# A change to a kernel

A Trainium2 kernel in Tile for eight cores. Each change is traced through the code before it is run; then its result is given, and at the end why.

## The inputs

From the reference program:

~~~python
kernel_name = 'mk_seq_postln_d1_jaxref_r8_38e36b'
~~~

The reference program's inputs, by name, type and shape, before any split over the cores:

~~~text
L0_attn_x: bfloat16 [32, 256, 128]
L0_attn_in_proj_w: bfloat16 [512, 128]
L0_attn_in_proj_b: bfloat16 [512]
L0_attn_conv_w: bfloat16 [256, 1, 4]
L0_attn_conv_b: bfloat16 [256]
L0_attn_A_log: bfloat16 [256, 16]
L0_attn_B_param: bfloat16 [256, 16]
L0_attn_C_param: bfloat16 [256, 16]
L0_attn_log_dt: bfloat16 [256]
L0_attn_out_proj_w: bfloat16 [128, 256]
L0_attn_out_proj_b: bfloat16 [128]
L0_ffn_shared_w1: bfloat16 [256, 128]
L0_ffn_shared_w2: bfloat16 [128, 256]
L0_ffn_expert_w1: bfloat16 [8, 256, 128]
L0_ffn_expert_w2: bfloat16 [8, 128, 256]
L0_ffn_router_w: bfloat16 [8, 128]
L0_ffn_ln_gamma: bfloat16 [128]
L0_ffn_ln_beta: bfloat16 [128]
~~~

## The kernel

This version passes the check below.

~~~python
import concourse.bass as bass
from concourse import mybir
from concourse.libnrt import PhysicalAddress, get_dma_mask_from_physical, logical_to_physical_core_id
from concourse.masks import make_identity
BF = mybir.dt.bfloat16
F32 = mybir.dt.float32
ALU = mybir.AluOpType
ACTF = mybir.ActivationFunctionType
AX = mybir.AxisListType.X
PSUM = bass.MemoryType.PSUM
SHARD = ("core_a", "core_b", "hbm")
EPS = 1e-5
def input_shard_spec():
    return {
        "L0_attn_x": (SHARD, None, None),
        "L0_attn_A_log": (SHARD, None),
        "L0_attn_B_param": (SHARD, None),
        "L0_attn_C_param": (SHARD, None),
        "L0_attn_log_dt": (SHARD,),
        "L0_ffn_expert_w1": (SHARD, None, None),
        "L0_ffn_expert_w2": (SHARD, None, None),
    }
def kernel(tc, ins, outs):
    nc = tc.nc
    with (
        tc.sbuf_pool(name="cst", bufs=1) as cp,
        tc.sbuf_pool(name="wk", bufs=2) as wk,
        tc.tile_pool(name="psz", bufs=3, space=PSUM) as psz,
        tc.tile_pool(name="psa", bufs=2, space=PSUM) as psa,
        tc.tile_pool(name="psm", bufs=2, space=PSUM) as psm,
        tc.manual_schedule(),
        nc.allow_non_contiguous_dma(reason="small parameter vectors, toeplitz reads"),
    ):
        _body(tc, nc, ins, outs[0], cp, wk, psz, psa, psm)
def _body(tc, nc, ins, out, cp, wk, psz, psa, psm):
    A = {k.replace("L0_attn_", "").replace("L0_ffn_", ""): v for k, v in ins.items()}
    def sb(shape, dt, name):
        return cp.tile(shape, dt, name=name)
    EWall = sb([128, 8, 4, 128], BF, "EWall")
    U = [sb([128, 1024], BF, f"U{c}") for c in range(2)]
    Yr = [sb([128, 4, 256], BF, f"Yr{i}") for i in range(2)]
    OUTg = [sb([128, 8, 2, 128], BF, f"OUTg{b}") for b in range(4)]
    kpar = sb([4, 4, 128], BF, "kpar")
    ldt = sb([4, 8], BF, "ldt")
    xs = sb([128, 4, 2, 128], BF, "xs")
    wx = sb([128, 2, 2, 128], BF, "wx")
    cw = sb([128, 2, 4], BF, "cw")
    cb = sb([128, 2], BF, "cb")
    ib = sb([128, 2], BF, "ib")
    ibr = sb([1, 256], BF, "ibr")
    gb = sb([128, 2], BF, "gb")
    wq = sb([128, 2, 4, 128], BF, "wq")
    opw = sb([128, 256], BF, "opw")
    rw = sb([8, 128], BF, "rw")
    bo = sb([128, 128], BF, "bo")
    ipw = A["in_proj_w"]
    warm = sb([128, 512], BF, "warm")
    ident = sb([128, 128], BF, "ident")
    tau = sb([128, 256], F32, "tau")
    xT = sb([128, 4, 259], BF, "xT")
    ones1 = sb([1, 1], BF, "ones1")
    tau2 = sb([128, 64], F32, "tau2")
    kmask = sb([128, 4, 2], F32, "kmask")
    hm2 = sb([128, 2], F32, "hm2")
    tri = sb([128, 64], BF, "tri")
    onesm = sb([128, 128], BF, "onesm")
    mhalf = sb([128, 8], F32, "mhalf")
    vidx = sb([128, 4, 8], F32, "vidx")
    chunks = [(0, 2), (2, 1), (3, 1)]
    hc = sb([128, 8, 128], BF, "hc")
    gbf = sb([128, 2], F32, "gbf")
    mv = sb([128, 8], F32, "mv")
    s = sb([128, 8], F32, "s")
    s1 = sb([128, 8], F32, "s1")
    C = [dict() for _ in chunks]
    H = [dict(), dict()]
    ph = {}
    def evac(b):
        nc.scalar.copy(hc[:, 2 * b:2 * b + 2].rearrange("p t d -> p (t d)"), prv[b][:])
    E1 = EPS * EPS / (1 + EPS)
    def stats(b):
        for t in range(2):
            sq = wk.tile([128, 128], BF, name="sq", tag="sq")
            p = hc[:, 2 * b + t, :]
            nc.vector.tensor_tensor_reduce(sq[:], p, p, 1.0 / 128, E1, ALU.mult, ALU.add, mv[:, 2 * b + t:2 * b + t + 1])
    def spow(b, nb):
        r = slice(2 * b, 2 * b + 2 * nb)
        nc.gpsimd.tensor_tensor(s[:, r], mv[:, r], mhalf[:, 0:2 * nb], ALU.pow)
    def s1pow(h):
        r = slice(4 * h, 4 * h + 4)
        nc.gpsimd.tensor_scalar(s1[:, r], mv[:, r], EPS - E1, None, ALU.add)
        nc.gpsimd.tensor_tensor(s1[:, r], s1[:, r], mhalf[:, 0:4], ALU.pow)
    dgs = {}
    def ln1_dg(b):
        for t in (2 * b, 2 * b + 1):
            dgs[t] = wk.tile([128, 128], BF, name="dg", tag="dg", bufs=8)
            nc.vector.tensor_scalar(dgs[t][:], ident[:], s[:, t:t + 1], None, ALU.mult)
    def ln1_mm(b):
        ph[b] = psm.tile([128, 2, 128], F32, name="ph", tag="m")
        for i in range(2):
            nc.tensor.matmul(ph[b][:, i, :], hc[:, 2 * b + i, :], dgs[2 * b + i][:], start=True, stop=True)
    hT = [sb([128, 512], BF, f"hT{h}") for h in range(2)]
    def ln1_hT(b, eng):
        dst = hT[b // 2][:, 256 * (b % 2):256 * (b % 2) + 256]
        src = ph[b][:].rearrange("p t k -> p (t k)")
        if eng == "act":
            nc.scalar.activation(dst, src, ACTF.Identity, bias=gbf[:, 1:2], scale=gbf[:, 0:1])
        else:
            nc.vector.tensor_scalar(dst, src, gbf[:, 0:1], gbf[:, 1:2], ALU.mult, ALU.add)
    def logits(h):
        d = H[h]
        d["pl"] = psm.tile([128, 4, 8], F32, name="pl", tag="m")
        for t in range(4):
            nc.tensor.matmul(d["pl"][:, t, :], hT[h][:, t * 128:(t + 1) * 128], rwT[:], start=True, stop=True)
    def route_a(h):
        d = H[h]
        lm = sb([128, 4], F32, f"lm{h}")
        nc.vector.tensor_reduce(lm[:], d["pl"][:], AX, ALU.max)
        nc.vector.tensor_tensor(dl[:, 4 * h:4 * h + 4], d["pl"][:], lm[:].unsqueeze(2).broadcast_to([128, 4, 8]), ALU.subtract)
    def route_b(h):
        d = H[h]
        vv = sb([128, 4, 8], F32, f"vv{h}")
        d["v"] = sb([128, 4], BF, f"v{h}")
        nc.vector.scalar_tensor_tensor(vv[:], dl[:, 4 * h:4 * h + 4], 0.0, vidx[:], ALU.is_ge, ALU.mult)
        nc.vector.tensor_reduce(d["v"][:], vv[:], AX, ALU.max)
    def spread_mm(h):
        d = H[h]
        if h == 0:
            d["pv"] = [psa.tile([128, 256], F32, name="pv", tag="r", bufs=2), psz.tile([128, 256], F32, name="pv", tag="z")]
        else:
            d["pv"] = [psm.tile([128, 256], F32, name="pv", tag="m") for _ in range(2)]
        for t in range(4):
            nc.tensor.matmul(d["pv"][t // 2][:, (t % 2) * 128:(t % 2) * 128 + 128],
                             d["v"][:, t:t + 1].broadcast_to([128, 128]), ident[:], start=True, stop=True)
    vb = [sb([128, 512], BF, f"vb{h}") for h in range(2)]
    def spread(h):
        nc.vector.tensor_copy(vb[h][:, 0:256], H[h]["pv"][0][:])
        nc.scalar.copy(vb[h][:, 256:512], H[h]["pv"][1][:])
    gs = sb([128, 8], F32, "gs")
    ge = sb([128, 8], F32, "ge")
    xg = sb([128, 8], F32, "xg")
    dl = sb([128, 8, 8], F32, "dl")
    th = sb([128, 8, 8], F32, "th")
    den = sb([128, 8, 8], F32, "den")
    x1g = sb([128, 8, 128], BF, "x1g")
    sx = sb([128, 8, 128], BF, "sx")
    def gate_a():
        nc.scalar.activation(th[:], dl[:], ACTF.Tanh, scale=-0.5)
        nc.gpsimd.tensor_scalar(den[:], th[:], 1.0, None, ALU.add)
        nc.gpsimd.tensor_scalar(th[:], th[:], -1.0, 1.0, ALU.mult, ALU.add)
    def gate_b():
        nc.vector.reciprocal(den[:], den[:])
        nc.gpsimd.tensor_tensor(th[:], th[:], den[:], ALU.mult)
    def gate_c():
        nc.vector.tensor_reduce(gs[:], th[:], AX, ALU.add)
        nc.gpsimd.tensor_tensor(xg[:], gs[:], s1[:], ALU.mult)
        for t in range(8):
            nc.gpsimd.tensor_scalar(x1g[:, t, :], hc[:, t, :], xg[:, t:t + 1], None, ALU.mult)
            if t == 3:
                nc.gpsimd.tensor_tensor(ge[:], gs[:], gs[:], ALU.mult)
                nc.gpsimd.tensor_scalar(ge[:], ge[:], EPS, None, ALU.mult)
    def mix(h, ts):
        for t in ts:
            nc.vector.scalar_tensor_tensor(sx[:, 4 * h + t, :], H[h]["pS"][:, t, :], gs[:, 4 * h + t:4 * h + t + 1],
                                           x1g[:, 4 * h + t, :], ALU.mult, ALU.add)
    def mix_mm(c):
        b0, nb = chunks[c]
        nc.tensor.matmul(C[c]["pR"][:].rearrange("p t k -> p (t k)"), ident[:],
                         sx[:, 2 * b0:2 * b0 + 2 * nb].rearrange("p t k -> p (t k)"), start=False, stop=False)
    def final_z(c):
        d = C[c]
        n = 2 * chunks[c][1]
        d["zf"] = sb([128, n, 128], BF, f"zf{c}")
        for t in range(0, n, 2):
            nc.scalar.copy(d["zf"][:, t:t + 2], d["pR"][:, t:t + 2])
    def final_a(c):
        d = C[c]
        b0, nb = chunks[c]
        n = 2 * nb
        v2 = sb([128, n], F32, f"v2{c}")
        zf = d["zf"]
        d["rs"] = sb([128, n], F32, f"rs{c}")
        d["OUT"] = sb([128, n, 128], BF, f"OUT{c}")
        for t in range(n):
            sq = wk.tile([128, 128], BF, name="sq", tag="sq")
            nc.vector.tensor_tensor_reduce(sq[:], zf[:, t, :], zf[:, t, :], 1.0 / 128,
                                           ge[:, 2 * b0 + t:2 * b0 + t + 1], ALU.mult, ALU.add, v2[:, t:t + 1])
        nc.gpsimd.tensor_tensor(d["rs"][:], v2[:], mhalf[:, 0:n], ALU.pow)
    def final_b(c, t, eng):
        d = C[c]
        if eng == "act":
            nc.scalar.mul(d["OUT"][:, t, :], d["zf"][:, t, :], d["rs"][:, t:t + 1])
        else:
            nc.vector.tensor_scalar(d["OUT"][:, t, :], d["zf"][:, t, :], d["rs"][:, t:t + 1], None, ALU.mult)
    ov = out.rearrange("(r b) (p t) d -> b p r (t d)", b=4, t=2)
    def send(c, i):
        b = chunks[c][0] + i
        src = C[c]["OUT"][:, 2 * i:2 * i + 2].rearrange("p t d -> p (t d)")
        got = OUTg[b][:].rearrange("p r t d -> p r (t d)")
        for arm in tc.SwitchCoreId([mybir.EngineType.Pool]):
            rank = arm.logical % 8
            phys = [logical_to_physical_core_id(arm.logical - rank + r, arm.node_id_4) for r in range(8)]
            if rank:
                to = PhysicalAddress.from_phys(phys[0], node_id=arm.node_id_4)
                co.remote_dma(got[:, rank], src, remote_sem=co.sems[b], pid=to.pnc, routing_id=to.rid,
                              dma_engine_mask=get_dma_mask_from_physical(arm.pa.phys, phys[0]))
            else:
                if b == 0:
                    co.wait_entry_barrier(synchronizes=[OUTg[0][:]])
                inc = sum(bin(get_dma_mask_from_physical(phys[r], phys[0])).count("1") for r in range(1, 8))
                co.wait_inc(co.sems[b], inc, acquire=[OUTg[b][:]])
        nc.sync.dma_start(out=ov[b][:, 0], in_=src)
        nc.sync.dma_start(out=ov[b][:, 1:8], in_=got[:, 1:8])
    if True:
        nc.vector.memset(warm[:], 0.0)
        nc.sync.dma_start(out=xs[:].rearrange("p b t d -> p b (t d)"),
                          in_=A["x"].rearrange("b (p t) d -> p b (t d)", t=2))
        nc.gpsimd.dma_start(out=ldt[:], in_=A["log_dt"].rearrange("(h g r) -> g r h", h=2, g=4))
        def kload(eng, i, name):
            src = A[name].rearrange("(h g r) n -> g r h n", h=2, g=4)
            eng.dma_start(out=kpar[:, i, :].rearrange("g (r h n) -> g r h n", r=4, h=2), in_=src)
        kload(nc.scalar, 0, "A_log")
        nc.scalar.dma_start(out=cw[:].rearrange("p c t -> p (c t)"),
                            in_=A["conv_w"].rearrange("(p c) o t -> p (c o t)", c=2))
        nc.sync.dma_start(out=wx[:, 0].rearrange("p c k -> p (c k)"),
                            in_=ipw[0:256, :].rearrange("(p c) k -> p (c k)", c=2))
        make_identity(nc, ident[:])
        nc.gpsimd.iota(tau[:], [[1, 256]], base=0, channel_multiplier=0, allow_small_or_imprecise_dtypes=True)
        nc.gpsimd.iota(tau2[:], [[1, 64]], base=-63, channel_multiplier=0, allow_small_or_imprecise_dtypes=True)
        nc.gpsimd.memset(xT[:, :, 0:3], 0.0)
        cctx = tc.collective(replica_groups=[list(range(8))], sems=5,
                             shared_outs=[EWall[:], U[0][:], U[1][:], Yr[0][:], Yr[1][:]])
        with cctx as cc:
            kload(nc.sync, 1, "B_param")
            kload(nc.sync, 2, "C_param")
            nc.gpsimd.dma_start(out=ib[:], in_=A["in_proj_b"][0:256].rearrange("(p c) -> p c", c=2))
            nc.gpsimd.dma_start(out=cb[:], in_=A["conv_b"].rearrange("(p c) -> p c", c=2))
            nc.gpsimd.memset(kmask[:], 1.0)
            nc.gpsimd.affine_select(out=kmask[:], in_=kmask[:], pattern=[[-32, 4], [-16, 2]], base=0,
                                    channel_multiplier=1, compare_op=ALU.is_ge, fill=0.0)
            nc.gpsimd.affine_select(out=kmask[:], in_=kmask[:], pattern=[[32, 4], [16, 2]], base=15,
                                    channel_multiplier=-1, compare_op=ALU.is_ge, fill=0.0)
            nc.vector.tensor_copy(kpar[:, 3, :].rearrange("g (c n) -> g c n", n=16),
                                  ldt[:].unsqueeze(2).broadcast_to([4, 8, 16]))
            diag = sb([128, 2, 4, 128], BF, "diag")
            for ct, eng in ((0, nc.vector), (1, nc.gpsimd)):
                eng.tensor_tensor(diag[:, ct], ident[:].unsqueeze(1).broadcast_to([128, 4, 128]),
                                  cw[:, ct, :].unsqueeze(2).broadcast_to([128, 4, 128]), ALU.mult)
            cwf = sb([128, 2, 4], F32, "cwf")
            bu = sb([128, 2], F32, "bu")
            pc = sb([128, 2, 3], F32, "pc")
            nc.gpsimd.tensor_tensor(cwf[:], cw[:], ib[:].unsqueeze(2).broadcast_to([128, 2, 4]), ALU.mult)
            nc.gpsimd.tensor_copy(pc[:, :, 2:3], cwf[:, :, 0:1])
            nc.gpsimd.tensor_tensor(pc[:, :, 1:2], cwf[:, :, 0:1], cwf[:, :, 1:2], ALU.add)
            nc.gpsimd.tensor_tensor(pc[:, :, 0:1], pc[:, :, 1:2], cwf[:, :, 2:3], ALU.add)
            nc.gpsimd.tensor_tensor(bu[:], pc[:, :, 0], cwf[:, :, 3], ALU.add)
            nc.gpsimd.tensor_tensor(bu[:], bu[:], cb[:], ALU.add)
            nc.gpsimd.memset(tri[:], 1.0)
            for h in range(2):
                nc.gpsimd.affine_select(out=tri[64 * h:64 * h + 64], in_=tri[64 * h:64 * h + 64], pattern=[[1, 64]],
                                        base=-63, channel_multiplier=1, compare_op=ALU.is_ge, fill=0.0)
            nc.gpsimd.memset(ones1[:], 1.0)
            nc.gpsimd.memset(onesm[:], 1.0 / 128)
            nc.gpsimd.memset(mhalf[:], -0.5)
            opb = sb([128, 8, 4, 8], BF, "opb")
            ibp = sb([1, 8, 4, 8], BF, "ibp")
            nc.sync.dma_start(out=wx[:, 1], in_=ipw[256:512, :].rearrange("(c p) k -> p c k", c=2))
            nc.sync.dma_start(out=ibr[:], in_=A["in_proj_b"][256:512].rearrange("(o d) -> o d", o=1))
            for o, (n1, n2) in enumerate((("expert_w1", "expert_w2"), ("shared_w1", "shared_w2"))):
                w1 = A[n1]
                w2 = A[n2]
                if o == 0:
                    w1 = w1.rearrange("e f d -> (e f) d")
                    w2 = w2.rearrange("e f d -> (e f) d")
                nc.sync.dma_start(out=wq[:, o, 0:2, :], in_=w1.rearrange("(h p) d -> p h d", h=2))
                nc.sync.dma_start(out=wq[:, o, 2:4, :].rearrange("p h d -> p (h d)"), in_=w2[:, :])
                if o == 0:
                    nc.sync.dma_start(out=opw[:], in_=A["out_proj_w"][:, :])
            nc.sync.dma_start(out=rw[:], in_=A["router_w"][:, :])
            nc.sync.dma_start(out=bo[:], in_=A["out_proj_b"].rearrange("(o d) -> o d", o=1).broadcast_to([128, 128]))
            nc.sync.dma_start(out=gb[:, 0:1], in_=A["ln_gamma"].rearrange("(p o) -> p o", o=1))
            nc.sync.dma_start(out=gb[:, 1:2], in_=A["ln_beta"].rearrange("(p o) -> p o", o=1))
            def warmup(n):
                pwm = psa.tile([128, 512], F32, name="pwm", tag="r", bufs=2)
                for _ in range(n):
                    nc.tensor.matmul(pwm[:], warm[:, 0:128], warm[:], start=True, stop=True)
            warmup(6)
            kp2 = psm.tile([128, 4, 4], BF, name="kp2", tag="m")
            for i in (0, 3):
                nc.tensor.transpose(kp2[:, i, :], kpar[:, i, :], ident[0:4, 0:4])
            rate = sb([128, 4], F32, "rate")
            edt = sb([128, 4], F32, "edt")
            wgt = sb([128, 4], F32, "wgt")
            kps = sb([128, 4, 4], F32, "kps")
            nc.vector.tensor_copy(kps[:, 0::3, :], kp2[:, 0::3, :])
            nc.vector.tensor_tensor(rate[:], kps[:, 0, :], kps[:, 3, :], ALU.add)
            nc.scalar.activation(rate[:], rate[:], ACTF.Exp)
            nc.scalar.activation(edt[:], kps[:, 3, :], ACTF.Exp)
            kE = sb([128, 4, 256], BF, "kE")
            kF = sb([128, 4, 64], F32, "kF")
            WT = sb([128, 2, 4, 128], BF, "WT")
            W2T = sb([128, 8, 4, 8], BF, "W2T")
            pws = {}
            def wtap(ct):
                pws[ct] = psm.tile([128, 4, 128], F32, name="pw", tag="m")
                nc.tensor.matmul(pws[ct][:], wx[:, 0, ct, :], diag[:, ct], start=True, stop=True)
            def xtrans(bp):
                px = psz.tile([128, 2, 2, 128], BF, name="px", tag="z")
                for b in range(2):
                    for tt in range(2):
                        nc.tensor.transpose(px[:, b, tt, :], xs[:, 2 * bp + b, tt, :], ident[:])
                return lambda: nc.vector.tensor_copy(
                    xT[:, 2 * bp:2 * bp + 2, 3:259].rearrange("k b (p t) -> k b p t", t=2),
                    px[:].rearrange("k b t p -> k b p t"))
            xT01 = xtrans(0)
            xT23 = xtrans(1)
            nc.vector.tensor_tensor(kF[:], rate[:].unsqueeze(2).broadcast_to([128, 4, 64]),
                                    tau2[:].unsqueeze(1).broadcast_to([128, 4, 64]), ALU.mult)
            for g in range(4):
                nc.scalar.activation(kE[:, g, :], tau[:], ACTF.Exp, scale=rate[:, g:g + 1])
                if g == 0:
                    nc.scalar.activation(kF[:], kF[:], ACTF.Exp)
            xT01()
            kp3 = psm.tile([128, 2, 4], BF, name="kp3", tag="m")
            for i in (1, 2):
                nc.tensor.transpose(kp3[:, i - 1, :], kpar[:, i, :], ident[0:4, 0:4])
            warmup(1)
            wtap(0)
            nc.vector.tensor_copy(WT[:, 0], pws[0][:])
            warmup(1)
            nc.vector.tensor_reduce(hm2[:], kmask[:].rearrange("p r h -> p h r"), AX, ALU.add)
            nc.vector.tensor_tensor(wgt[:], edt[:], kp3[:, 0, :], ALU.mult)
            nc.vector.tensor_tensor(wgt[:], wgt[:], kp3[:, 1, :], ALU.mult)
            wm = sb([128, 4, 2], F32, "wm")
            nc.vector.tensor_tensor(wm[:], wgt[:].unsqueeze(2).broadcast_to([128, 4, 2]),
                                    hm2[:].unsqueeze(1).broadcast_to([128, 4, 2]), ALU.mult)
            klhs = sb([128, 4, 2, 64], BF, "klhs")
            nc.vector.tensor_tensor(klhs[:], kF[:].unsqueeze(2).broadcast_to([128, 4, 2, 64]),
                                    wm[:].unsqueeze(3).broadcast_to([128, 4, 2, 64]), ALU.mult)
            xT23()
            wtap(1)
            nc.scalar.copy(WT[:, 1], pws[1][:])
            sc = sb([128, 2, 3], F32, "sc")
            hs = sb([128, 2, 3], F32, "hs")
            nhs = sb([128, 2, 3], F32, "nhs")
            EW = sb([128, 2, 4, 128], BF, "EW")
            qa = [sb([128, 4, 128], BF, f"qa{o}") for o in range(2)]
            qb = [sb([128, 4, 128], BF, f"qb{o}") for o in range(2)]
            def quant1(o):
                nc.vector.tensor_reduce(sc[:, o, 0:2], wq[:, o, 0:2, :], AX, ALU.add, apply_absolute_value=True)
                nc.vector.tensor_reduce(sc[:, o, 2:3], wq[:, o, 2:4, :].rearrange("p h d -> p (h d)"), AX, ALU.add,
                                        apply_absolute_value=True)
            def quant2(o):
                nc.vector.tensor_scalar(sc[:, o, 0:2], sc[:, o, 0:2], 1.0 / 128, EPS, ALU.mult, ALU.max)
                nc.vector.tensor_scalar(sc[:, o, 2:3], sc[:, o, 2:3], 1.0 / 256, EPS, ALU.mult, ALU.max)
                nc.vector.tensor_scalar(hs[:, o], sc[:, o], 0.5, None, ALU.mult)
                nc.vector.tensor_scalar(nhs[:, o], sc[:, o], -0.5, None, ALU.mult)
            def quant3(o, j):
                lo, hi = ((0, 1), (1, 2), (2, 4))[j]
                nc.vector.tensor_scalar(qa[o][:, lo:hi, :], wq[:, o, lo:hi, :], hs[:, o, j:j + 1], sc[:, o, j:j + 1],
                                        ALU.is_gt, ALU.mult)
                (nc.vector if o else nc.gpsimd).tensor_scalar(qb[o][:, lo:hi, :], wq[:, o, lo:hi, :], nhs[:, o, j:j + 1], sc[:, o, j:j + 1],
                                        ALU.is_lt, ALU.mult)
            def quant4(o):
                nc.vector.tensor_tensor(qa[o][:], qa[o][:], qb[o][:], ALU.subtract)
            cen = sb([128, 128], BF, "cen")
            nc.gpsimd.tensor_tensor(cen[:], ident[:], onesm[:], ALU.subtract)
            def quant_t(o):
                pe = psm.tile([128, 4, 128], F32, name="pe", tag="m")
                for j in range(4):
                    nc.tensor.matmul(pe[:, j, :], qa[o][:, j, :], ident[:] if j < 2 else cen[:], start=True, stop=True)
                nc.scalar.copy(EW[:, o], pe[:])
            u = [sb([128, 4, 256], BF, f"u{c}") for c in range(2)]
            T = [sb([128, 8, 256], BF, f"T{q}") for q in range(2)]
            pTs = {}
            def kmm(q):
                for rg in range(4):
                    pool, tag = ((psa, "r"), (psm, "m"))[rg // 2]
                    pT = pTs[q, rg] = pool.tile([128, 2, 256], F32, name="pT", tag=tag, bufs=2)
                    for ii in range(2):
                        g = 2 * q + ii
                        nc.tensor.matmul(pT[:, ii, :], klhs[32 * rg:32 * rg + 32, g].rearrange("p h s -> p (h s)"),
                                         kE[32 * rg:32 * rg + 32, g, :], start=True, stop=True, tile_position=(32 * rg, 0))
            def kev(q, rg, eng):
                if eng == "act":
                    nc.scalar.copy(T[q][:, rg::4, :], pTs[q, rg][:])
                else:
                    nc.vector.tensor_copy(T[q][:, rg::4, :], pTs[q, rg][:])
            def kmaskT(q):
                nc.gpsimd.tensor_tensor(T[q][:, :, 0:64], T[q][:, :, 0:64], tri[:].unsqueeze(1).broadcast_to([128, 8, 64]),
                                        ALU.mult)
            def upart(ct, bp):
                pu = psz.tile([128, 2, 256], F32, name="pu", tag="z")
                for k in range(4):
                    nc.tensor.matmul(pu[:], WT[:, ct, k, :], xT[:, bp * 2:bp * 2 + 2, k:k + 256], start=(k == 0),
                                     stop=(k == 3))
                nc.vector.tensor_tensor(pu[:, :, 0:3], pu[:, :, 0:3], pc[:, ct, :].unsqueeze(1).broadcast_to([128, 2, 3]),
                                        ALU.subtract)
                nc.scalar.activation(u[ct][:, bp * 2:bp * 2 + 2, ::-1], pu[:], ACTF.Silu, bias=bu[:, ct:ct + 1])
            def usend(ct):
                return cc.remote_dma_broadcast_einops(
                    U[ct][:], u[ct][:].rearrange("p b t -> p (b t)"),
                    remote_sem=cc.sems[ct], rearrange="R (S a) f -> S (R a) f", sizes={"a": 16})
            nc.gpsimd.tensor_copy(ibp[:], ibr[:].rearrange("o (r i j) -> o i j r", r=8, i=8))
            upart(0, 0)
            kmm(0)
            kev(0, 0, "dve")
            kev(0, 1, "act")
            upart(0, 1)
            uinc = [usend(0)]
            kev(0, 2, "dve")
            kev(0, 3, "act")
            upart(1, 0)
            kmm(1)
            kev(1, 0, "dve")
            upart(1, 1)
            uinc.append(usend(1))
            kmaskT(0)
            kev(1, 1, "act")
            kev(1, 2, "dve")
            kev(1, 3, "act")
            kmaskT(1)
            nc.gpsimd.tensor_copy(opb[:], opw[:].rearrange("o (r i j) -> o i j r", r=8, i=8))
            pw2 = psm.tile([128, 2, 128], BF, name="pw2", tag="m")
            for ct in range(2):
                nc.tensor.transpose(pw2[:, ct, :], wx[:, 1, ct, :], ident[:])
            nc.vector.tensor_copy(W2T[:].rearrange("k i j r -> k r i j"),
                                  pw2[:].rearrange("k c (r i j) -> k (c r) i j", r=4, i=8))
            nc.gpsimd.iota(vidx[:], [[0, 4], [-1, 8]], base=8, channel_multiplier=0, allow_small_or_imprecise_dtypes=True)
            ibp4 = sb([1, 8, 4, 32], BF, "ibp4")
            nc.vector.tensor_copy(ibp4[:], ibp[:].rearrange("o i j r -> o i (j r)").unsqueeze(2).broadcast_to([1, 8, 4, 32]))
            pb2 = psm.tile([128, 8], F32, name="pb2", tag="m")
            for i in range(8):
                nc.tensor.matmul(pb2[:, i:i + 1], ibp4[:, i].rearrange("o b q -> o (b q)"), ones1[:], start=True, stop=True)
            b2 = sb([128, 8], F32, "b2")
            nc.vector.tensor_copy(b2[:], pb2[:])
            gate2 = [sb([128, 2, 2, 256], BF, f"gate2{i}") for i in range(2)]
            def gates(q, h, pool, tag):
                pg = pool.tile([128, 2, 256], F32, name="pg", tag=tag)
                for ii in range(2):
                    i = 4 * h + 2 * q + ii
                    for b in range(4):
                        nc.tensor.matmul(pg[32 * b:32 * b + 32, ii, :], W2T[:, i].rearrange("k j r -> k (j r)"),
                                         xT[:, b, 3:259], start=True, stop=True, tile_position=(0, 32 * b))
                for ii in range(2):
                    i = 4 * h + 2 * q + ii
                    nc.scalar.activation(gate2[q][:, h, ii], pg[:, ii], ACTF.Silu, bias=b2[:, i:i + 1])
            opb4 = sb([128, 8, 4, 32], BF, "opb4")
            def opb_spread():
                nc.vector.tensor_copy(opb4[:], opb[:].rearrange("o i j r -> o i (j r)").unsqueeze(2).broadcast_to([128, 8, 4, 32]))
            UT = [sb([128, 4, 8, 4, 8], BF, f"UT{c}") for c in range(2)]
            idh = ident[:].rearrange("p (r h a) -> p h r a", r=8, h=2)
            idm = sb([128, 2, 64], BF, "idm")
            nc.vector.tensor_copy(idm[:].rearrange("p h (r a) -> p h r a", r=8), idh)
            def utrans(ct, kk):
                pt = psa.tile([128, 2, 4, 64], F32, name="pt", tag="r", bufs=2)
                for k2 in range(2):
                    k = 2 * kk + k2
                    for b in range(4):
                        s0 = b * 256 + (3 - k) * 64
                        for h in range(2):
                            nc.tensor.matmul(pt[64 * h:64 * h + 64, k2, b, :], U[ct][:, s0:s0 + 64], idm[:, h],
                                             start=True, stop=True, tile_position=(0, 64 * h))
                dst = UT[ct][:, 2 * kk:2 * kk + 2].rearrange("s k a b r -> s k b r a")
                src = pt[:].rearrange("s k b (r a) -> s k b r a", r=8)
                for k2 in range(2):
                    if kk == 0 or ct == 0:
                        nc.vector.tensor_copy(dst[:, k2], src[:, k2])
                    else:
                        nc.scalar.copy(dst[:, k2], src[:, k2])
            opT = sb([128, 8, 128], BF, "opT")
            def opw_t(h):
                po = psm.tile([128, 4, 128], F32, name="po", tag="m")
                for i in range(4):
                    nc.tensor.matmul(po[:, i, :], opb4[:, 4 * h + i].rearrange("o b q -> o (b q)"), cen[:], start=True,
                                     stop=True)
                nc.scalar.copy(opT[:, 4 * h:4 * h + 4], po[:])
            Ys = [sb([128, 2, 2, 256], BF, f"Ys{i}") for i in range(2)]
            yinc = []
            pY = {}
            def conv(ct, q):
                for h in range(2):
                    if (q, h) not in pY:
                        if (q, h) == (1, 1):
                            pY[q, h] = psa.tile([128, 2, 256], F32, name="pY", tag="s", bufs=1)
                        else:
                            pY[q, h] = psz.tile([128, 2, 256], F32, name="pY", tag="z")
                for ii in range(2):
                    for k in range(4):
                        for j in (ct, ct + 2):
                            for h in range(2):
                                ap = 2 * (2 * q + ii) + j // 2
                                nc.tensor.matmul(
                                    pY[q, h][32 * j:32 * j + 32, ii, 64 * k:256],
                                    UT[ct][64 * h:64 * h + 64, k, ap].rearrange("s b r -> s (b r)"),
                                    T[q][64 * h:64 * h + 64, 4 * ii + j, 0:256 - 64 * k],
                                    start=(k == 0), stop=(k == 3), tile_position=(64 * h, 32 * j))
            def ysend(q):
                nc.vector.tensor_copy(Ys[q][:, 0], pY[q, 0][:])
                nc.scalar.copy(Ys[q][:, 1], pY[q, 1][:])
                yinc.append(cc.remote_dma_broadcast_einops(
                    Yr[q][:].rearrange("p i t -> p (i t)"), Ys[q][:].rearrange("p h i t -> p (h i t)"),
                    remote_sem=cc.sems[2 + q], rearrange="R (j b S) f -> S (b j R) f", sizes={"j": 4, "b": 4}))
            gates(0, 0, psz, "z")
            gates(0, 1, psz, "z")
            quant1(0)
            quant2(0)
            warmup(2)
            cc.wait_inc(cc.sems[0], uinc[0], acquire=[U[0][:]])
            utrans(0, 0)
            utrans(0, 1)
            conv(0, 0)
            conv(0, 1)
            for j in range(3):
                quant3(0, j)
            cc.wait_inc(cc.sems[1], uinc[1], acquire=[U[1][:]])
            utrans(1, 0)
            utrans(1, 1)
            conv(1, 0)
            ysend(0)
            conv(1, 1)
            ysend(1)
            quant4(0)
            quant_t(0)
            einc = cc.remote_dma_broadcast_einops(
                EWall[:].rearrange("p r j k -> p r (j k)"), EW[:, 0].rearrange("p j k -> p (j k)"),
                remote_sem=cc.sems[4], repeat="R p f -> S p R f")
            for o in OUTg:
                nc.gpsimd.memset(o[:], 0.0)
            gates(1, 0, psm, "m")
            gates(1, 1, psm, "m")
            opb_spread()
            opw_t(0)
            opw_t(1)
            po2 = psm.tile([128, 8], BF, name="po2", tag="m")
            nc.tensor.transpose(po2[:], rw[:], ident[0:8, 0:8])
            rwT = sb([128, 8], BF, "rwT")
            nc.vector.tensor_copy(rwT[:], po2[:])
            bom = sb([128, 1], F32, "bom")
            nc.vector.tensor_reduce(bom[:], bo[:], AX, ALU.add)
            nc.vector.tensor_scalar(bom[:], bom[:], 1.0 / 128, None, ALU.mult)
            bo4 = sb([128, 2, 128], BF, "bo4")
            nc.vector.tensor_scalar(bo4[:], bo[:].unsqueeze(1).broadcast_to([128, 2, 128]), bom[:, 0:1], None, ALU.subtract)
            nc.vector.tensor_copy(gbf[:], gb[:])
            nc.vector.tensor_scalar(gbf[:, 0:1], gbf[:, 0:1], (1.0 + EPS) ** -0.5, None, ALU.mult)
            quant1(1)
            quant2(1)
            quant3(1, 0)
            prv = [psz.tile([128, 256], F32, name="pr", tag="z") for b in range(3)]
            prv.append(psa.tile([128, 256], F32, name="pr3", tag="s", bufs=1))
            for b in range(4):
                nc.tensor.matmul(prv[b][:], onesm[:], bo4[:].rearrange("o t d -> o (t d)"), start=True, stop=False)
                for tt in range(2):
                    nc.tensor.matmul(prv[b][:, tt * 128:tt * 128 + 128], xT[:, b, 3 + tt::2], cen[:], start=False,
                                     stop=False)
            quant3(1, 1)
            quant3(1, 2)
            quant4(1)
            quant_t(1)
            warmup(3)
            for q in range(2):
                cc.wait_inc(cc.sems[2 + q], yinc[q], acquire=[Yr[q][:]])
                g = wk.tile([128, 4, 256], BF, name="g", tag="g")
                nc.vector.tensor_tensor(g[:], Yr[q][:], gate2[q][:].rearrange("p h i t -> p (h i) t"), ALU.mult)
                for h in range(2):
                    for ii in range(2):
                        for tt in range(2):
                            for b in range(4):
                                nc.tensor.matmul(prv[b][:, tt * 128:tt * 128 + 128], g[32 * b:32 * b + 32, 2 * h + ii, tt::2],
                                                 opT[32 * b:32 * b + 32, 4 * h + 2 * q + ii, :], start=False,
                                                 stop=(q == 1 and h == 1 and ii == 1 and tt == 1), tile_position=(32 * b, 0))
            cc.wait_inc(cc.sems[4], einc, acquire=[EWall[:]])
            for b in range(4):
                evac(b)
                stats(b)
                if b == 1:
                    spow(0, 2)
            spow(2, 2)
            s1pow(0)
            s1pow(1)
            for b in range(2):
                ln1_dg(b)
                ln1_mm(b)
                ln1_hT(b, "act")
            ln1_dg(2)
            logits(0)
            ln1_mm(2)
            ln1_hT(2, "act")
    with tc.collective(replica_groups=[list(range(8))], sems=4, shared_outs=[o[:] for o in OUTg]) as co:
        steps = [(0, 8), (3, 8)] + [(c, e) for c in range(3) for e in range(8)]
        hm = {}
        Ms = {}
        def mask(i):
            if i <= 15:
                h, e = divmod(i, 8)
                Ms[i] = wk.tile([128, 512], BF, name="M", tag="M", bufs=3)
                nc.vector.tensor_scalar(Ms[i][:], vb[h][:], float(8 - e), None, ALU.is_equal)
        def masked(i):
            if i <= 15:
                h, e = divmod(i, 8)
                hm[i] = wk.tile([128, 512], BF, name="hm", tag="hm" if h == 0 else f"hm{i}", bufs=4 if h == 0 else 1)
                nc.vector.tensor_tensor(hm[i][:], hT[h][:], Ms[i][:], ALU.mult)
        se_ = {}
        def w1(k):
            c, e = steps[k]
            W = EW[:, 1] if e == 8 else EWall[:, e]
            if e == 8:
                rhs = hT[k][:]
            elif c == 0:
                rhs = hm[e][:]
            else:
                rhs = hm[8 + e][:, 256 * (c - 1):256 * c]
            N = rhs.shape[1]
            se = se_[k] = wk.tile([128, 2, N], BF, name="se", tag=f"se{N}", bufs=4)
            if N == 256:
                pz = psz.tile([128, 2, N], F32, name="pz", tag="z")
                for f in range(2):
                    nc.tensor.matmul(pz[:, f, :], W[:, f, :], rhs, start=True, stop=True)
                nc.scalar.activation(se[:], pz[:], ACTF.Silu)
            else:
                for f in range(2):
                    pz = psz.tile([128, N], F32, name="pz", tag="z")
                    nc.tensor.matmul(pz[:], W[:, f, :], rhs, start=True, stop=True)
                    nc.scalar.activation(se[:, f, :], pz[:], ACTF.Silu)
        def w2(k):
            c, e = steps[k]
            W = EW[:, 1] if e == 8 else EWall[:, e]
            se = se_[k]
            n = se[:].shape[2] // 128
            if e == 8:
                acc = H[k]["pS"] = psa.tile([128, n, 128], F32, name="pS", tag="s", bufs=1)
            else:
                if e == 0:
                    C[c]["pR"] = psa.tile([128, n, 128], F32, name="pR", tag="r", bufs=2)
                acc = C[c]["pR"]
            for t in range(n):
                for f in range(2):
                    nc.tensor.matmul(acc[:, t, :], se[:, f, t * 128:(t + 1) * 128], W[:, 2 + f, :],
                                     start=(e in (0, 8) and t == 0 and f == 0),
                                     stop=(e >= 7 and t == n - 1 and f == 1))
        items = {2: (2,), 3: (3,), 4: (4,), 5: (5,), 6: (6, 7), 7: (8,), 8: (9, 10), 9: (11,), 10: (12,), 11: (13,),
                 12: (14,), 13: (15,)}
        fill = {
            2: [gate_a, lambda: spread_mm(1)],
            3: [lambda: spread(1), gate_b],
            4: [gate_c],
            6: [lambda: mix(0, (0, 1))],
            7: [lambda: mix(0, (2, 3))],
            8: [lambda: mix_mm(0), lambda: w2(1)],
            10: [lambda: final_z(0), lambda: mix(1, (0, 1))],
            11: [lambda: final_a(0), lambda: mix(1, (2, 3))],
            13: [lambda: mix_mm(1)],
            14: [lambda: final_b(0, 0, "dve"), lambda: final_b(0, 1, "dve"), lambda: send(0, 0),
                 lambda: final_b(0, 2, "dve"), lambda: final_b(0, 3, "dve"), lambda: send(0, 1)],
            19: [lambda: final_z(1)],
            20: [lambda: final_a(1)],
            21: [lambda: mix_mm(2)],
            22: [lambda: final_b(1, 0, "dve"), lambda: final_b(1, 1, "dve"), lambda: send(1, 0)],
        }
        w1(0)
        ln1_dg(3)
        route_a(0)
        ln1_mm(3)
        route_b(0)
        ln1_hT(3, "dve")
        spread_mm(0)
        spread(0)
        mask(0)
        mask(1)
        masked(0)
        logits(1)
        w1(1)
        mask(2)
        masked(1)
        route_a(1)
        w1(2)
        w2(0)
        route_b(1)
        for k in range(2, len(steps)):
            if k > 2:
                w1(k)
                if k < 11:
                    w2(k - 1)
                elif k > 11:
                    w2(k - 2)
            for i in items.get(k, ()):
                mask(i + 1)
                masked(i)
            for f in fill.get(k, ()):
                f()
        w2(len(steps) - 2)
        w2(len(steps) - 1)
        final_z(2)
        final_a(2)
        final_b(2, 1, "act")
        final_b(2, 0, "dve")
        send(2, 0)
~~~

## The check

Each version is built for the chip and then run in the instruction-level simulator with its race detector on. The run must end, and the outputs must be finite and agree with the reference within bounds. A version can fail by a data race, a semaphore race, a deadlock, NaN or inf, wrong values, a read of memory that it has not written, or a refusal by the build. The simulator fills memory that was never written with NaN and refuses most reads of bytes that still belong to an earlier tile. Tile gives a tile its slot at its first write; tiles of one tag take their slots in the order in which the code first writes them, while other ready work may be reordered; a deadlock over slots is found when the kernel is built.

## Change 1, to the kernel above

~~~diff
--- before.py
+++ after.py
@@ -233,15 +233,58 @@
         with cctx as cc:
             kload(nc.sync, 1, "B_param")
             kload(nc.sync, 2, "C_param")
-            nc.gpsimd.dma_start(out=ib[:], in_=A["in_proj_b"][0:256].rearrange("(p c) -> p c", c=2))
-            nc.gpsimd.dma_start(out=cb[:], in_=A["conv_b"].rearrange("(p c) -> p c", c=2))
             nc.gpsimd.memset(kmask[:], 1.0)
             nc.gpsimd.affine_select(out=kmask[:], in_=kmask[:], pattern=[[-32, 4], [-16, 2]], base=0,
                                     channel_multiplier=1, compare_op=ALU.is_ge, fill=0.0)
             nc.gpsimd.affine_select(out=kmask[:], in_=kmask[:], pattern=[[32, 4], [16, 2]], base=15,
                                     channel_multiplier=-1, compare_op=ALU.is_ge, fill=0.0)
+            nc.gpsimd.dma_start(out=ib[:], in_=A["in_proj_b"][0:256].rearrange("(p c) -> p c", c=2))
+            nc.gpsimd.dma_start(out=cb[:], in_=A["conv_b"].rearrange("(p c) -> p c", c=2))
             nc.vector.tensor_copy(kpar[:, 3, :].rearrange("g (c n) -> g c n", n=16),
                                   ldt[:].unsqueeze(2).broadcast_to([4, 8, 16]))
+            opb = sb([128, 8, 4, 8], BF, "opb")
+            ibp = sb([1, 8, 4, 8], BF, "ibp")
+            nc.sync.dma_start(out=wx[:, 1], in_=ipw[256:512, :].rearrange("(c p) k -> p c k", c=2))
+            nc.sync.dma_start(out=ibr[:], in_=A["in_proj_b"][256:512].rearrange("(o d) -> o d", o=1))
+            for o, (n1, n2) in enumerate((("expert_w1", "expert_w2"), ("shared_w1", "shared_w2"))):
+                w1 = A[n1]
+                w2 = A[n2]
+                if o == 0:
+                    w1 = w1.rearrange("e f d -> (e f) d")
+                    w2 = w2.rearrange("e f d -> (e f) d")
+                nc.sync.dma_start(out=wq[:, o, 0:2, :], in_=w1.rearrange("(h p) d -> p h d", h=2))
+                nc.sync.dma_start(out=wq[:, o, 2:4, :].rearrange("p h d -> p (h d)"), in_=w2[:, :])
+                if o == 0:
+                    nc.sync.dma_start(out=opw[:], in_=A["out_proj_w"][:, :])
+            nc.sync.dma_start(out=rw[:], in_=A["router_w"][:, :])
+            nc.sync.dma_start(out=bo[:], in_=A["out_proj_b"].rearrange("(o d) -> o d", o=1).broadcast_to([128, 128]))
+            nc.sync.dma_start(out=gb[:, 0:1], in_=A["ln_gamma"].rearrange("(p o) -> p o", o=1))
+            nc.sync.dma_start(out=gb[:, 1:2], in_=A["ln_beta"].rearrange("(p o) -> p o", o=1))
+            def warmup(n, cols=512):
+                pwm = psa.tile([128, 512], F32, name="pwm", tag="r", bufs=2)
+                for _ in range(n):
+                    nc.tensor.matmul(pwm[:, 0:cols], warm[:, 0:128], warm[:, 0:cols], start=True, stop=True)
+            warmup(6)
+            kp2 = psm.tile([128, 4, 4], BF, name="kp2", tag="m")
+            for i in (0, 3):
+                nc.tensor.transpose(kp2[:, i, :], kpar[:, i, :], ident[0:4, 0:4])
+            rate = sb([128, 4], F32, "rate")
+            edt = sb([128, 4], F32, "edt")
+            wgt = sb([128, 4], F32, "wgt")
+            kps = sb([128, 4, 4], F32, "kps")
+            nc.vector.tensor_reduce(hm2[:], kmask[:].rearrange("p r h -> p h r"), AX, ALU.add)
+            nc.vector.tensor_copy(kps[:, 0::3, :], kp2[:, 0::3, :])
+            nc.vector.tensor_tensor(rate[:], kps[:, 0, :], kps[:, 3, :], ALU.add)
+            nc.scalar.activation(rate[:], rate[:], ACTF.Exp)
+            nc.scalar.activation(edt[:], kps[:, 3, :], ACTF.Exp)
+            kE = sb([128, 4, 256], BF, "kE")
+            kF = sb([128, 4, 64], F32, "kF")
+            nc.gpsimd.tensor_tensor(kF[:], rate[:].unsqueeze(2).broadcast_to([128, 4, 64]),
+                                    tau2[:].unsqueeze(1).broadcast_to([128, 4, 64]), ALU.mult)
+            for g in range(4):
+                nc.scalar.activation(kE[:, g, :], tau[:], ACTF.Exp, scale=rate[:, g:g + 1])
+            nc.scalar.activation(kF[:], kF[:], ACTF.Exp)
+            nc.scalar.activation(warm[0:1, 0:1], warm[0:1, 0:1], ACTF.Silu)
             diag = sb([128, 2, 4, 128], BF, "diag")
             for ct, eng in ((0, nc.vector), (1, nc.gpsimd)):
                 eng.tensor_tensor(diag[:, ct], ident[:].unsqueeze(1).broadcast_to([128, 4, 128]),
@@ -262,84 +305,36 @@
             nc.gpsimd.memset(ones1[:], 1.0)
             nc.gpsimd.memset(onesm[:], 1.0 / 128)
             nc.gpsimd.memset(mhalf[:], -0.5)
-            opb = sb([128, 8, 4, 8], BF, "opb")
-            ibp = sb([1, 8, 4, 8], BF, "ibp")
-            nc.sync.dma_start(out=wx[:, 1], in_=ipw[256:512, :].rearrange("(c p) k -> p c k", c=2))
-            nc.sync.dma_start(out=ibr[:], in_=A["in_proj_b"][256:512].rearrange("(o d) -> o d", o=1))
-            for o, (n1, n2) in enumerate((("expert_w1", "expert_w2"), ("shared_w1", "shared_w2"))):
-                w1 = A[n1]
-                w2 = A[n2]
-                if o == 0:
-                    w1 = w1.rearrange("e f d -> (e f) d")
-                    w2 = w2.rearrange("e f d -> (e f) d")
-                nc.sync.dma_start(out=wq[:, o, 0:2, :], in_=w1.rearrange("(h p) d -> p h d", h=2))
-                nc.sync.dma_start(out=wq[:, o, 2:4, :].rearrange("p h d -> p (h d)"), in_=w2[:, :])
-                if o == 0:
-                    nc.sync.dma_start(out=opw[:], in_=A["out_proj_w"][:, :])
-            nc.sync.dma_start(out=rw[:], in_=A["router_w"][:, :])
-            nc.sync.dma_start(out=bo[:], in_=A["out_proj_b"].rearrange("(o d) -> o d", o=1).broadcast_to([128, 128]))
-            nc.sync.dma_start(out=gb[:, 0:1], in_=A["ln_gamma"].rearrange("(p o) -> p o", o=1))
-            nc.sync.dma_start(out=gb[:, 1:2], in_=A["ln_beta"].rearrange("(p o) -> p o", o=1))
-            def warmup(n):
-                pwm = psa.tile([128, 512], F32, name="pwm", tag="r", bufs=2)
-                for _ in range(n):
-                    nc.tensor.matmul(pwm[:], warm[:, 0:128], warm[:], start=True, stop=True)
-            warmup(6)
-            kp2 = psm.tile([128, 4, 4], BF, name="kp2", tag="m")
-            for i in (0, 3):
-                nc.tensor.transpose(kp2[:, i, :], kpar[:, i, :], ident[0:4, 0:4])
-            rate = sb([128, 4], F32, "rate")
-            edt = sb([128, 4], F32, "edt")
-            wgt = sb([128, 4], F32, "wgt")
-            kps = sb([128, 4, 4], F32, "kps")
-            nc.vector.tensor_copy(kps[:, 0::3, :], kp2[:, 0::3, :])
-            nc.vector.tensor_tensor(rate[:], kps[:, 0, :], kps[:, 3, :], ALU.add)
-            nc.scalar.activation(rate[:], rate[:], ACTF.Exp)
-            nc.scalar.activation(edt[:], kps[:, 3, :], ACTF.Exp)
-            kE = sb([128, 4, 256], BF, "kE")
-            kF = sb([128, 4, 64], F32, "kF")
             WT = sb([128, 2, 4, 128], BF, "WT")
             W2T = sb([128, 8, 4, 8], BF, "W2T")
             pws = {}
             def wtap(ct):
                 pws[ct] = psm.tile([128, 4, 128], F32, name="pw", tag="m")
                 nc.tensor.matmul(pws[ct][:], wx[:, 0, ct, :], diag[:, ct], start=True, stop=True)
+            pxs = {}
             def xtrans(bp):
-                px = psz.tile([128, 2, 2, 128], BF, name="px", tag="z")
+                px = pxs[bp] = psz.tile([128, 2, 2, 128], BF, name="px", tag="z")
                 for b in range(2):
                     for tt in range(2):
                         nc.tensor.transpose(px[:, b, tt, :], xs[:, 2 * bp + b, tt, :], ident[:])
-                return lambda: nc.vector.tensor_copy(
-                    xT[:, 2 * bp:2 * bp + 2, 3:259].rearrange("k b (p t) -> k b p t", t=2),
-                    px[:].rearrange("k b t p -> k b p t"))
-            xT01 = xtrans(0)
-            xT23 = xtrans(1)
-            nc.vector.tensor_tensor(kF[:], rate[:].unsqueeze(2).broadcast_to([128, 4, 64]),
-                                    tau2[:].unsqueeze(1).broadcast_to([128, 4, 64]), ALU.mult)
-            for g in range(4):
-                nc.scalar.activation(kE[:, g, :], tau[:], ACTF.Exp, scale=rate[:, g:g + 1])
-                if g == 0:
-                    nc.scalar.activation(kF[:], kF[:], ACTF.Exp)
-            xT01()
+            def xcopy(bp):
+                nc.vector.tensor_copy(xT[:, 2 * bp:2 * bp + 2, 3:259].rearrange("k b (p t) -> k b p t", t=2),
+                                      pxs[bp][:].rearrange("k b t p -> k b p t"))
+            xtrans(0)
+            xtrans(1)
+            xcopy(0)
             kp3 = psm.tile([128, 2, 4], BF, name="kp3", tag="m")
             for i in (1, 2):
                 nc.tensor.transpose(kp3[:, i - 1, :], kpar[:, i, :], ident[0:4, 0:4])
-            warmup(1)
             wtap(0)
             nc.vector.tensor_copy(WT[:, 0], pws[0][:])
-            warmup(1)
-            nc.vector.tensor_reduce(hm2[:], kmask[:].rearrange("p r h -> p h r"), AX, ALU.add)
             nc.vector.tensor_tensor(wgt[:], edt[:], kp3[:, 0, :], ALU.mult)
             nc.vector.tensor_tensor(wgt[:], wgt[:], kp3[:, 1, :], ALU.mult)
             wm = sb([128, 4, 2], F32, "wm")
             nc.vector.tensor_tensor(wm[:], wgt[:].unsqueeze(2).broadcast_to([128, 4, 2]),
                                     hm2[:].unsqueeze(1).broadcast_to([128, 4, 2]), ALU.mult)
-            klhs = sb([128, 4, 2, 64], BF, "klhs")
-            nc.vector.tensor_tensor(klhs[:], kF[:].unsqueeze(2).broadcast_to([128, 4, 2, 64]),
-                                    wm[:].unsqueeze(3).broadcast_to([128, 4, 2, 64]), ALU.mult)
-            xT23()
-            wtap(1)
-            nc.scalar.copy(WT[:, 1], pws[1][:])
+            xcopy(1)
+            warmup(2, 256)
             sc = sb([128, 2, 3], F32, "sc")
             hs = sb([128, 2, 3], F32, "hs")
             nhs = sb([128, 2, 3], F32, "nhs")
@@ -401,25 +396,30 @@
                 return cc.remote_dma_broadcast_einops(
                     U[ct][:], u[ct][:].rearrange("p b t -> p (b t)"),
                     remote_sem=cc.sems[ct], rearrange="R (S a) f -> S (R a) f", sizes={"a": 16})
-            nc.gpsimd.tensor_copy(ibp[:], ibr[:].rearrange("o (r i j) -> o i j r", r=8, i=8))
+            klhs = sb([128, 4, 2, 64], BF, "klhs")
             upart(0, 0)
+            nc.vector.tensor_tensor(klhs[:], kF[:].unsqueeze(2).broadcast_to([128, 4, 2, 64]),
+                                    wm[:].unsqueeze(3).broadcast_to([128, 4, 2, 64]), ALU.mult)
+            wtap(1)
+            nc.vector.tensor_copy(WT[:, 1], pws[1][:])
+            upart(0, 1)
+            uinc = [usend(0)]
             kmm(0)
             kev(0, 0, "dve")
             kev(0, 1, "act")
-            upart(0, 1)
-            uinc = [usend(0)]
+            upart(1, 0)
             kev(0, 2, "dve")
+            upart(1, 1)
+            uinc.append(usend(1))
             kev(0, 3, "act")
-            upart(1, 0)
+            kmaskT(0)
             kmm(1)
             kev(1, 0, "dve")
-            upart(1, 1)
-            uinc.append(usend(1))
-            kmaskT(0)
             kev(1, 1, "act")
             kev(1, 2, "dve")
             kev(1, 3, "act")
             kmaskT(1)
+            nc.gpsimd.tensor_copy(ibp[:], ibr[:].rearrange("o (r i j) -> o i j r", r=8, i=8))
             nc.gpsimd.tensor_copy(opb[:], opw[:].rearrange("o (r i j) -> o i j r", r=8, i=8))
             pw2 = psm.tile([128, 2, 128], BF, name="pw2", tag="m")
             for ct in range(2):
~~~

### Trace

1. The hunks, in order.
   - Hunk 1 moves the `ib` and `cb` loads below the `kmask` work. It pulls the weight loads, `warmup`, `kp2`, `kps`, `rate`, `edt`, `kE` and `kF` above `diag`. It adds a `cols` argument to `warmup`, moves `hm2` up and the `kF` multiply to `nc.gpsimd`, and adds an in-place Silu on `warm[0:1, 0:1]`.
   - Hunk 2 deletes the old places, splits `xtrans` into `xtrans`/`xcopy` through a dict `pxs`, drops two `warmup(1)`, adds `warmup(2, 256)`, and takes out `klhs` and `wtap(1)`.
   - Hunk 3 places `klhs` after `upart(0, 0)`, then `wtap(1)` with its copy on VectorE. It reorders `upart`, `usend`, `kmm` and `kev`, and moves the `ibp` copy after `kmaskT(1)`.
   - Tags touched: "m" (2 slots), "z" (3), "r" (2). Semaphores touched: only the position of `cc.sems[0]` and `cc.sems[1]` sends.

2. Do all names exist before use? `opb`, `ibp`, `kE`, `kF`, `kps`, `rate`, `edt` and `wgt` are each declared once, now earlier. `klhs` is declared just before `upart(0, 0)` and first read in `kmm(0)`. `wm` precedes `klhs`. `xT01` and `xT23` have no remaining callers; `xcopy(0)` and `xcopy(1)` stand in, and `pxs[bp]` is filled by `xtrans` before each. `WT` and `pws` come before `wtap(0)`. `diag` now follows `kF` but still precedes `wtap(0)`.

3. Who writes the inputs of the moved reads? `hm2` reads `kmask`, whose memset and two `affine_select` lines are above it. `cwf` reads `ib` and `bu` reads `cb`; both loads sit after the selects but still above `cwf`. `kp2` transposes `kpar[:, 0]` (A_log, loaded before the collective) and `kpar[:, 3]` (copied from `ldt` just above). `kp3` uses slots 1 and 2, loaded at the head of the block. `kps[:, 1:3]` stays unwritten, but only 0 and 3 are read. `ibp` is copied after `kmaskT(1)` and read by `ibp4` further down, so that closes on program order.

4. `nc.gpsimd.tensor_tensor(kF[:], rate..., tau2..., ALU.mult)`: is it legal there? `kF`, `rate` and `tau2` are SBUF F32 tiles, and the Trainium skill bars GpSimd from PSUM, where none of them lies. `rate` is written by the ScalarE Exp printed above, a cross-engine dependency that Tile orders. `tau2` comes from an iota on GpSimd before the collective, also a tracked dependency. `kF` is then overwritten in place by the ScalarE Exp after the four `kE` lines, and `klhs` reads it later. The value is the same as before: exp(rate * tau2).

5. The Silu on `warm[0:1, 0:1]`: could it race with the matmuls or poison `warm`? It reads 0.0 from the memset and writes Silu(0) = 0. `warmup(6)` reads `warm` earlier, so ScalarE must wait on those matmuls; `warmup(2, 256)`, `warmup(2)` and `warmup(3)` read afterwards and must wait on ScalarE. All are tile accesses under known names. `pwm` is never read, so its value could not matter either.

6. Can that wait form a cycle? PE stands at `warmup(2, 256)` until the ScalarE Silu. ScalarE needs before it: `rate`, `edt`, four `kE`, `kF`. `rate` needs VectorE's `kps`, which needs `kp2` on PE, issued earlier. `kF` needs the GpSimd multiply, whose predecessors on that queue are the kmask work and two DMA issues. None of these waits on PE work past `warmup(2, 256)`. No cycle.

7. `warmup(2, 256)`: output `pwm[:, 0:256]`, moving `warm[:, 0:256]`, stationary 128 columns; shapes agree and 1 KiB fits one bank.

8. Tag "m" by hand. kp2 takes slot 0, kp3 slot 1, pw0 slot 0 (kp2 released by the `kps` copy, long issued). pw1 takes slot 0 again, after the `WT[:, 0]` copy, which is issued on VectorE before kp3's readers, the two `wgt` multiplies. In `kmm(0)`, rg 2 takes slot 1 after the two `wgt` multiplies and rg 3 takes slot 0 after the `WT[:, 1]` copy. In `kmm(1)`, rg 2 needs `kev(0, 2)` and rg 3 needs `kev(0, 3)`; both are issued above `kmm(1)`. pw2 then needs `kev(1, 2)`, also above. Every release precedes its taker in code.

9. Tag "z". px0 slot 0, px1 slot 1, pu(0,0) slot 2. pu(0,1) takes slot 0 after `xcopy(0)`; pu(1,0) takes slot 1 after `xcopy(1)`; pu(1,1) takes slot 2 after the first Silu. The first `pg` takes slot 0 after the second Silu. All are issued earlier. Tag "r": `pwm` in 0, `pwm` in 1, then pT(0,0) and pT(0,1), then `kmm(1)` after `kev(0, 0)` and `kev(0, 1)`. That is fine too.

10. Does the delayed `kev(0, 3, "act")` stall anyone into a cycle? ScalarE now runs `kev(0, 1)`, Silu(1,0), Silu(1,1), `kev(0, 3)`. Silu(1,0) and Silu(1,1) need PE `upart(1, ...)`, which on PE follow `kmm(0)` and precede `kmm(1)`. PE waits for `kev(0, 3)` only in `kmm(1)`. VectorE order: the subtract for (1,0), `kev(0, 2)`, the subtract for (1,1). Each needs only PE work already issued.

11. `upart(0, 0)` reads `WT[:, 0]`, `xT[:, 0:2]`, `pc` and `bu`, all written above. `upart(0, 1)` reads `xT[:, 2:4]`, written by `xcopy(1)`. `upart(1, 0)` reads `WT[:, 1]`, now copied by VectorE from F32 PSUM to bf16 SBUF, one PSUM input. `wtap(1)` needs `diag[:, 1]`, made on GpSimd ahead of `usend(0)`.

12. Masks and sends. `kmaskT(0)` follows `kev(0, 0)` through `kev(0, 3)`, and `kmaskT(1)` follows all of `kev(1, ...)`, so each covers fully written `T[q]`. Is `usend(0)` complete data? Both `upart(0, ...)` precede it, filling batches 0–1 and 2–3 of `u[0]`; likewise for `u[1]`. The semaphores stay `cc.sems[0]` and `cc.sems[1]`, one send each, and `uinc` keeps its order for the two waits. The internals of the broadcast are not printed.

13. PSUM collisions: each `kmm` row group writes its own full-bank tile ([128, 2, 256] F32 = 2 KiB), so row tiles do not share a bank. The skill's bank rule between engines is met by tile dependencies.

14. Weighing: no fault was found. The riskiest new access is the ScalarE write to `warm` between matmul reads; it is closed by program order around `warmup(2, 256)` and by the value staying 0. The forecast is that the version passes.

Verdict before the run: it passes the check (chance of passing: 93 in 100).

### Result

The version passed the check.

## Why change 1 passed

A near version read memory that it had not written, or went out of bounds:

~~~text
concourse.bass_interp.WorkerFailure: Worker process crashed during simulation: 5 (exit code 1)
Worker 5 raised RuntimeError: Attempt to read data for sbuf tensor T0_284 (id: 83) accessed memory that's partially uninitialized
~~~

From that version to this one:

~~~diff
--- before.py
+++ after.py
@@ -412,6 +412,6 @@
             upart(1, 1)
             uinc.append(usend(1))
+            kev(0, 3, "act")
             kmaskT(0)
-            kev(0, 3, "act")
             kmm(1)
             kev(1, 0, "dve")
~~~

The change could most easily have broken where ScalarE's `kev(0, 3, "act")` was pushed down the code, because `kmaskT(0)` reads what it writes. `kev(q, rg, eng)` fills `T[q][:, rg::4, :]`, so `rg` 3 supplies indices 3 and 7 of the eight. `kmaskT(0)` reads and rewrites `T[q][:, :, 0:64]`, all eight indices.

Tile takes dependencies from the order in which the code issues accesses, so the mask waits for the fourth copy only if that copy stands first. In this version `kev(0, 3, "act")` follows `uinc.append(usend(1))` and precedes `kmaskT(0)`. That order keeps it right.

The near version differs only in swapping these two lines. There the GpSimd multiply was issued with indices 3 and 7 still unwritten, and the simulator stopped on "partially uninitialized" data in an SBUF tensor. The message calls the tensor `T0_284`, which fits tile `T0`. Without that check the later copy would also have overwritten the masked columns of indices 3 and 7 with unmasked values (not run).

The rule comes from the message and the check's stated handling of unwritten memory, together with the slices in the code.

On a chip. No chip run of this version is shown, and a pass in the simulator leaves that open.

The trace in hindsight. The forecast was right. Step 12 decided it: it states that `kmaskT(0)` follows `kev(0, 0)` through `kev(0, 3)`, which is exactly the order the near version breaks, though it did not spell out the `rg::4` indices and step 14 named the write to `warm` as the riskiest access instead. Step 6 lists too few GpSimd predecessors of the `kF` multiply: among others, the `ldt` load, the two iotas and the `xT` memset also stand ahead of it on that queue. None of them waits for TensorE, so there is still no cycle. The tiles in steps 8 and 9 fit into two "m" and three "z" slots. The pass settles the doubts about slot cycles, the in-place Silu and the GpSimd multiply for the checker. Step 12 noted that the broadcast's internals are not printed and did not lean on them.

To carry over. When evacuations that each fill a strided part of one tile are spread out among other work, check that every part is written, in code order, before the first operation that reads the whole tile.
